# A change to a kernel

A Trainium2 kernel in raw Bass. Each change is traced through the code before it is run; then its result is given, and at the end why.

## The inputs

The reference program's inputs, by name, type and shape:

~~~text
x: float32 [32, 128, 256]
ctx_1024: float32 [32, 128, 256]
condB_tau: float32 [32]
fside_BxS2_0: float32 [32, 128]
condB_pt: float32 [32]
_lenS2: int32 [32]
L0_xcond_Wq: float32 [256, 256]
L0_xcond_bq: float32 [256]
L0_xcond_Wk: float32 [256, 256]
L0_xcond_bk: float32 [256]
L0_xcond_Wv: float32 [256, 256]
L0_xcond_bv: float32 [256]
L0_xcond_Wo: float32 [256, 256]
L0_xcond_bo: float32 [256]
L0_ffn_gate: float32 [256, 8]
L0_ffn_W1: float32 [8, 256, 1024]
L0_ffn_b1: float32 [8, 1024]
L0_ffn_W2: float32 [8, 1024, 256]
L0_ffn_b2: float32 [8, 256]
L0_ffn_Ws1: float32 [256, 1024]
L0_ffn_bs1: float32 [1024]
L0_ffn_Ws2: float32 [1024, 256]
L0_ffn_bs2: float32 [256]
L1_xcond_Wq: float32 [256, 256]
L1_xcond_bq: float32 [256]
L1_xcond_Wk: float32 [256, 256]
L1_xcond_bk: float32 [256]
L1_xcond_Wv: float32 [256, 256]
L1_xcond_bv: float32 [256]
L1_xcond_Wo: float32 [256, 256]
L1_xcond_bo: float32 [256]
L1_ffn_w_gate: float32 [1024, 256]
L1_ffn_w_up: float32 [1024, 256]
L1_ffn_w_down: float32 [256, 1024]
L2_xcond_W_a: float32 [256, 256]
L2_xcond_W_c: float32 [256, 512]
L2_ffn_bn_gamma: float32 [256]
L2_ffn_bn_beta: float32 [256]
L2_ffn_w_q: float32 [2048, 256]
L2_ffn_keys_p: float32 [8, 64, 2, 128]
L2_ffn_down: float32 [16384, 256]
L2_ffn_up: float32 [16384, 256]
L3_xcond_Wq: float32 [256, 256]
L3_xcond_bq: float32 [256]
L3_xcond_Wk: float32 [256, 256]
L3_xcond_bk: float32 [256]
L3_xcond_Wv: float32 [256, 256]
L3_xcond_bv: float32 [256]
L3_xcond_Wo: float32 [256, 256]
L3_xcond_bo: float32 [256]
L3_ffn_gate_w: float32 [8, 256]
L3_ffn_expert_w: float32 [8, 256, 256]
~~~

## The kernel

This version passes the check below. Parts that the changes do not touch are left out, as marked.

~~~python
from contextlib import ExitStack
import concourse.bass as bass
from concourse import mybir
ALU = mybir.AluOpType
ACT = mybir.ActivationFunctionType
F32 = mybir.dt.float32
BF16 = mybir.dt.bfloat16
F16 = mybir.dt.float16
I32 = mybir.dt.int32
U32 = mybir.dt.uint32
AX_X = mybir.AxisListType.X
P = 128
TILES = 32
D = 256
KC = D // P
# ... lines 16 to 18 left out
G = 4
GT = G * P
GROUPS = TILES // G
# ... lines 22 to 82 left out
def at_start(t, n):
    return isinstance(t, int) and t < n
# ... lines 85 to 92 left out
def is_last(g):
    return isinstance(g, int) and g == GROUPS - 1
def attention(nc, keep, tag, w, ctxT, following, load_first=False, integers=None):
    with ExitStack() as ctx:
# ... lines 97 to 134 left out
        ps_m = bank("m")
# ... lines 136 to 141 left out
        k_full, k_taken, k_ready = sem("k_full"), sem("k_taken"), sem("k_ready")
        xn_ready, xt_full, xt_taken = sem("xn_ready"), sem("xt_full"), sem("xt_taken")
        q_full, q_taken = sem("q_full"), sem("q_taken")
        v_full, v_taken = sem("v_full"), sem("v_taken")
        s_full, max_ready, p_ready = sem("s_full"), sem("max_ready"), sem("p_ready")
        t_full, t_taken = sem("t_full"), sem("t_taken")
        o_full, den_ready, o_taken = sem("o_full"), sem("den_ready"), sem("o_taken")
        y_full, y_taken, tmp_ready, x_ready = sem("y_full"), sem("y_taken"), sem("tmp_ready"), sem("x_ready")
        row_link = sem("row_link")
        ctx_v = ctxT.rearrange("(k p) n -> p k n", p=P)
        block = ctx.enter_context(nc.Block())
        @block.sync
        def _(sp):
            def load(g):
                s = g % 2
                sp.dma_start(ctx_t[:, s, :, :], ctx_v[:, :, g * GT:(g + 1) * GT]).then_inc(ctx_loaded[s], 16)
                sp.dma_start(tau[:, s, :], keep["tau"][:, g * GT:(g + 1) * GT]).then_inc(ctx_loaded[s], 16)
                sp.dma_start(delta[:, s, :], keep["delta"][:, g * GT:(g + 1) * GT]).then_inc(ctx_loaded[s], 16)
            load(0)
            if load_first:
                w.load(sp)
            load(1)
            following.load(sp)
            for g in range(2, GROUPS):
                sp.wait_ge(v_full, 2 * (g - 2) + 2)
                sp.wait_ge(k_ready, KC * (g - 2) + KC)
                sp.wait_ge(delta_ready, g - 1)
                load(g)
        @block.scalar
        def _(act):
            def keys(g, c, src):
                n = g * KC + c
                act.wait_ge(k_full, n + 1)
                if not at_start(n, 2):
                    act.wait_ge(k_ready, n - 1)
                act.activation(kraw[:, c % 2, :], src, ACT.Identity, bias=bk[:, c:c + 1]).then_inc(k_taken, 1)
            def norm(g):
                for u in range(G):
                    t = g * G + u
                    ins = act.activation(xn[:, u:u + 1, :], X[:, t:t + 1, :], ACT.Identity,
                                         scale=rstd[:, t:t + 1], bias=nmr[:, t:t + 1])
                ins.then_inc(xn_ready, 1)
            def columns(g, n, src):
                act.wait_ge(xt_full, g * 2 + n + 1)
                act.activation(xnT[:, :, n * 256:(n + 1) * 256], src.rearrange("p (k n) -> p k n", k=KC),
                               ACT.Copy).then_inc(xt_taken, 1)
            def queries(g, s, c, src):
                act.wait_ge(q_full, g * KC + c + 1)
                for e in range(2):
                    ins = act.activation(qT[:, s, e, c, :], src, ACT.Identity, scale=marks[:, e:e + 1],
                                         bias=bq4[:, e, c:c + 1])
                ins.then_inc(q_taken, 1)
            def values(g, s, n, src):
                act.wait_ge(v_full, g * 2 + n + 1)
                pairs = v[:, s, n * HEADS:(n + 1) * HEADS, :].rearrange("p a (b e) -> p a b e", b=3)
                act.activation(pairs[:, :, 0:3:2, :], src.rearrange("p (a b e) -> p a b e", b=2, e=DK),
                               ACT.Copy).then_inc(v_taken, 1)
            def exps(t, j):
                act.wait_ge(t_full, t * 4 + j + 1)
                act.activation(pT[:, 4 * j:4 * j + 4, :], ps_t[j % 2][:, :].rearrange("p (h n) -> p h n", h=4),
                               ACT.Exp).then_inc(t_taken, 1)
            def outputs(t, parity):
                act.wait_ge(y_full, t + 1)
                if not at_start(t, 2):
                    act.wait_ge(x_ready, t - 1)
                act.activation(y[:, parity, :], ps_m[:, 0:D], ACT.Copy).then_inc(y_taken, 1)
            def group(g, s):
                more = not is_last(g)
# ... lines 210 to 238 stand in the diff
                        integers.rounded(act, 2 * (t - ROUND_FROM))
                        integers.rounded(act, 2 * (t - ROUND_FROM) + 1)
            act.activation(rstd[:, :], MV[:, :, 1], ACT.Sqrt, bias=keep["eps"][:, 0:1]).then_inc(rstd_sq, 1)
            w.wait(act)
            for c in range(KC):
                keys(0, c, s_banks[c])
            act.wait_ge(norm_ready, 1)
            norm(0)
            values(0, 0, 0, ps_o[:, :])
            values(0, 0, 1, ps_m[:, :])
            for n in range(2):
                columns(0, n, ps_t[n][:, :])
# ... lines 251 to 256 stand in the diff
        @block.gpsimd
        def _(pool):
            def split(g, s):
                link = Tally(delta_link, g, 5)
                if not at_start(g, 1):
                    pool.wait_ge(delta_ready, g)
                pool.wait_ge(ctx_loaded[s], (g - s) * 24 + 48)
                for n, part in enumerate((delta[:, s, :], rest[:, :])):
                    link.inc(pool.tensor_copy(piece[:, n, :], part))
                    pool.wait_ge(link.sem, link.base + link.n)
                    link.inc(pool.tensor_tensor(piece[:, 2 + n, :], piece[:, n, :],
                                                marks[:, 2 + n:3 + n].broadcast_to([P, GT]), ALU.mult))
                    pool.wait_ge(link.sem, link.base + link.n)
                    ins = pool.tensor_tensor(rest[:, :] if n == 0 else delta3[:, s, :], part, piece[:, 2 + n, :], ALU.add)
                    if n == 0:
                        link.inc(ins)
                        pool.wait_ge(link.sem, link.base + link.n)
                ins.then_inc(delta_ready, 1)
                link.close()
            def keys(g, s, c):
                pool.wait_ge(k_taken, g * KC + c + 1)
                pool.tensor_tensor(kT[:, s, c, :], kraw[:, c % 2, :], tau[:, s, :], ALU.mult).then_inc(k_ready, 1)
            def rows(t, parity):
                x = X[:, t:t + 1, :]
                if not at_start(t, 2):
                    pool.wait_ge(x_ready, t - 1)
                pool.tensor_tensor(tmp[:, parity:parity + 1, :], x,
                                   bo2[:, :].rearrange("p (a n) -> p a n", a=1), ALU.add).then_inc(tmp_ready, 1)
                pool.wait_ge(tmp_ready, t + 1)
                pool.wait_ge(y_taken, t + 1)
                pool.tensor_tensor(x, y[:, parity, :].rearrange("p (a n) -> p a n", a=1),
                                   tmp[:, parity:parity + 1, :], ALU.add).then_inc(x_ready, 1)
            def group(g, s):
# ... lines 290 to 301 stand in the diff
            for c in range(KC):
                keys(0, 0, c)
            pool.wait_ge(bo_taken, 1)
            groups(pool, group)
            for t in (TILES - 2, TILES - 1):
                rows(t, t % 2)
        @block.tensor
        def _(pe):
            def keys(g, s, c, dst):
                if c == 0:
                    pe.wait_ge(ctx_loaded[s], (g - s) * 24 + 48)
                for k in range(KC):
                    ins = pe.matmul(dst, wk[:, k, c * P:(c + 1) * P], ctx_t[:, s, k, :], start=(k == 0),
                                    stop=(k == KC - 1))
                ins.then_inc(k_full, 1)
            def columns(g, n, dst):
                pe.wait_ge(xn_ready, g + 1)
                for u in (2 * n, 2 * n + 1):
                    for k in range(KC):
                        at = k * 256 + (u % 2) * P
                        ins = pe.transpose(dst[:, at:at + P], xn[:, u, k * P:(k + 1) * P], ident[:, :])
                ins.then_inc(xt_full, 1)
            def queries(g, c, dst):
                pe.wait_ge(xt_taken, g * 2 + 2)
                for k in range(KC):
                    ins = pe.matmul(dst, wq[:, k, c * P:(c + 1) * P], xnT[:, k, :], start=(k == 0),
                                    stop=(k == KC - 1))
                ins.then_inc(q_full, 1)
            def values(s, n, dst):
                for u in range(2):
                    at = (2 * n + u) * P
                    for k in range(KC):
                        ins = pe.matmul(dst[:, u * D:(u + 1) * D], ctx_t[:, s, k, at:at + P], wv[:, k, :],
                                        start=(k == 0), stop=(k == KC - 1))
                ins.then_inc(v_full, 1)
            def scores(g, s, u):
                t = g * G + u
                if not at_start(t, 1):
                    pe.wait_ge(p_ready, t * 2)
                if u == 0:
                    pe.wait_ge(delta_ready, g + 1)
                    pe.wait_ge(q_taken, g * KC + KC)
                    pe.wait_ge(k_ready, g * KC + KC)
                at = slice(u * P, (u + 1) * P)
                for r in range(4):
                    row = slice(32 * r, 32 * r + 3)
                    each = delta3[row, s, at].rearrange("p (a n) -> p a n", a=1).broadcast_to([3, 4, P])
                    pe.matmul(ps_s[:, r, :, :], ones_h[row, :], each, start=True, stop=False, skip_group_check=True)
                for c in range(KC):
                    for e in range(2):
                        for r in range(4):
                            row = slice(32 * r, 32 * r + 32)
                            ins = pe.matmul(ps_s[:, r, 2 * c + e, :], qT[row, s, e, c, at], kT[row, s, c, at],
                                            start=False, stop=True, skip_group_check=True)
                ins.then_inc(s_full, 1)
            def turn_probs(t, parity, j):
                pe.wait_ge(p_ready, t * 2 + j // 2 + 1)
                if not (at_start(t, 1) and j < 2):
                    pe.wait_ge(t_taken, t * 4 + j - 1)
                for c in range(4):
                    ins = pe.transpose(ps_t[j % 2][:, c * P:(c + 1) * P], probs[:, parity, j, c, :], ident[:, :])
                ins.then_inc(t_full, 1)
            def weighted_values(g, s, u, j):
                t = g * G + u
                if j == 0:
                    if not at_start(t, 1):
                        pe.wait_ge(o_taken, t)
                    if u == 0:
                        pe.wait_ge(v_taken, g * 2 + 2)
                pe.wait_ge(t_taken, t * 4 + j + 1)
                at, half = j // 2 * P, j % 2 * DK
                for c in range(4):
                    pair = u * HEADS // 2 + 4 * (j // 2) + c
                    pe.matmul(ps_o[32 * c:32 * c + 32, at:at + P], v[:, s, pair, half:half + 32], pT[:, 4 * j + c, :],
                              start=(j == 0), stop=(j % 2 == 1), skip_group_check=True)
                for c in range(4):
                    ins = pe.matmul(ps_o[32 * c:32 * c + 32, D + at:D + at + P], ones[:, half:half + 32],
                                    pT[:, 4 * j + c, :], start=False, stop=(j % 2 == 1), skip_group_check=True)
                if j == 3:
                    ins.then_inc(o_full, 1)
            def output_rows(t, parity):
                pe.wait_ge(o_taken, t + 1)
# ... lines 384 to 452 stand in the diff
            pe.wait_ge(bvw_ready, 2)
            for k in range(KC):
                ins = pe.matmul(ps_m[:, 0:D], bvw[:, k, :], wo[:, k, :], start=(k == 0), stop=(k == KC - 1))
            ins.then_inc(bo_full, 1)
            values(0, 0, ps_o[:, :])
            pe.wait_ge(bo_taken, 1)
            values(0, 1, ps_m[:, :])
            for n in range(2):
                columns(0, n, ps_t[n][:, :])
            for c in range(KC):
                queries(0, c, s_banks[2 + c])
            pe.wait_ge(zero_ready, 4)
            scores(0, 0, 0)
            groups(pe, group)
            for t in (TILES - 2, TILES - 1):
                pe.wait_ge(y_taken, t)
                output_rows(t, t % 2)
        @block.vector
        def _(dve):
            def softmax(t, parity):
                dve.wait_ge(s_full, t + 1)
                halves = [ps_s[:, :, 2 * n:2 * n + 2, :] for n in range(2)]
                maxima = [mx[:, 8 * n:8 * n + 8].rearrange("p (r c) -> p r c", c=2) for n in range(2)]
                for n in range(2):
                    dve.tensor_reduce(maxima[n], halves[n], AX_X, ALU.max).then_inc(max_ready, 1)
                if not at_start(t, 2):
                    dve.wait_ge(t_full, t * 4 - 4)
                for n in range(2):
                    dve.wait_ge(max_ready, t * 2 + n + 1)
                    dve.tensor_tensor(probs[:, parity, 2 * n:2 * n + 2, :, :].rearrange("p c r n -> p r c n"), halves[n],
                                      mx[:, 8 * n:8 * n + 8].rearrange("p (r c a) -> p r c a", c=2, a=1).broadcast_to(
                                          [P, 4, 2, P]), ALU.subtract).then_inc(p_ready, 1)
            def divide(t, parity):
                dve.wait_ge(o_full, t + 1)
                dve.reciprocal(rden[:, :], ps_o[:, D:2 * D]).then_inc(den_ready, 1)
                if not at_start(t, 2):
                    dve.wait_ge(y_full, t - 1)
                dve.wait_ge(den_ready, t + 1)
                dve.tensor_tensor(oT[:, parity, :, :], ps_o[:, 0:D].rearrange("p (k n) -> p k n", k=KC),
                                  rden[:, :].rearrange("p (k n) -> p k n", k=KC), ALU.mult).then_inc(o_taken, 1)
            def row_stats(t):
                link = Tally(row_link, t, 2)
                dve.wait_ge(x_ready, t + 1)
                finish_rows(dve, keep, link, t, bst)
                link.close()
            def group(g, s):
                for u in range(G):
# ... lines 500 to 509 stand in the diff
                        integers.limited(dve, (t - ROUND_FROM - 5) // 4)
            dve.memset(v[:, :, :, DK:2 * DK], 0.0).then_inc(zero_ready, 1)
            ones_v = ones[:, :].rearrange("p (a b) -> p a b", a=3)
            dve.memset(ones_v[:, 1, :], 0.0).then_inc(zero_ready, 1)
            dve.memset(ones_v[:, 0:3:2, :], 1.0).then_inc(zero_ready, 1)
            dve.memset(ones_h[:, :], 1.0 / DK ** 0.5).then_inc(zero_ready, 1)
            w.wait(dve)
            for k in range(KC):
                dve.tensor_scalar(bvw[:, k, :], ident[:, :], 0.0, bv[:, k:k + 1], ALU.mult, ALU.add).then_inc(bvw_ready, 1)
            for e in range(2):
                ins = dve.tensor_scalar(bq4[:, e, :], bq[:, :], marks[:, e:e + 1], None, ALU.mult)
            ins.then_inc(bias_ready, 1)
            dve.wait_ge(rstd_sq, 1)
            dve.reciprocal(rstd[:, :], rstd[:, :]).then_inc(rstd_ready, 1)
            dve.wait_ge(rstd_ready, 1)
            dve.scalar_tensor_tensor(nmr[:, :], MV[:, :, 0], -1.0, rstd[:, :], ALU.mult, ALU.mult).then_inc(norm_ready, 1)
            dve.wait_ge(bo_full, 1)
            dve.tensor_tensor(bo2[:, :], ps_m[:, 0:D], bo[:, :], ALU.add).then_inc(bo_taken, 1)
            softmax(0, 0)
            groups(dve, group)
            divide(TILES - 1, (TILES - 1) % 2)
            for t in (TILES - 2, TILES - 1):
                row_stats(t)
INNER = 1024
ROUND = 12582912.0
TOTALS_AT = 4 * G + 1
ROUND_FROM = TOTALS_AT + 1
class BitWeights:
    names = ("gate", "up", "down")
    def __init__(self, nc, keep, w):
        self.stack = ExitStack()
        self.w = w
        self.raw = [w.at[n] for n in self.names]
        def sb(name, shape, dt=F32):
            return self.stack.enter_context(nc.sbuf_tensor(f"bq_{name}", shape, dt, side="right"))
        self.wb = {n: sb(n, [P, KC * INNER], BF16) for n in self.names}
        self.sized = sb("sized", [P, KC * INNER])
        self.ones = sb("ones", [P, P])
        self.asum = sb("asum", [P, 3])
        self.wmean = sb("wmean", [P, 4])
        self.wscale = sb("wscale", [P, 3])
        self.shift = sb("shift", [P, 2])
        self.consts, self.sums_ready, self.summed = (
            keep["semaphore"]("bq_consts"), keep["semaphore"]("bq_sums_ready"), keep["semaphore"]("bq_summed"))
        self.mean_link, self.scales_ready = keep["semaphore"]("bq_mean_link"), keep["semaphore"]("bq_scales_ready")
        self.shifted, self.whole, self.clipped = (
            keep["semaphore"]("bq_shifted"), keep["semaphore"]("bq_whole"), keep["semaphore"]("bq_clipped"))
    def constants(self, pool):
        pool.memset(self.ones[:, :], 1.0).then_inc(self.consts, 1)
        pool.memset(self.wmean[:, :], 0.0).then_inc(self.consts, 1)
        pool.memset(self.shift[:, 0:1], ROUND).then_inc(self.consts, 1)
        pool.memset(self.shift[:, 1:2], -ROUND).then_inc(self.consts, 1)
    def magnitudes(self, act, n):
        if n == 0:
            self.w.wait(act)
        else:
            act.wait_ge(self.sums_ready, n)
        act.activation(self.sized[:, :], self.raw[n][:, :], ACT.Abs,
                       accum_out=self.asum[:, n:n + 1]).then_inc(self.sums_ready, 1)
    def totals(self, pe, dst):
        pe.wait_ge(self.consts, 4)
        pe.wait_ge(self.sums_ready, 3)
        pe.matmul(dst, self.ones[:, :], self.asum[:, :], start=True, stop=True,
                  skip_group_check=True).then_inc(self.summed, 1)
    def scales(self, dve, src):
        dve.wait_ge(self.consts, 4)
        dve.wait_ge(self.summed, 1)
        dve.tensor_scalar(self.wmean[:, 0:3], src, 1.0 / (D * INNER), 1e-5, ALU.mult, ALU.max).then_inc(
            self.mean_link, 1)
        dve.wait_ge(self.mean_link, 1)
# ... lines 580 to 612 left out
def shared_ffn(nc, keep, w, probs, idx, row_dram, sum_dram, load_held, following):
# ... lines 614 to 618 left out
    with ExitStack() as ctx:
# ... lines 620 to 635 left out
        before = sb("before", [P, P])
# ... lines 637 to 730 left out
        def _(act):
            layer_norm_scale(act, None, keep, rstd, rstd_sq, rstd_done)
            w.wait(act)
            def columns(g):
                for i in range(2):
                    first.wait_full(act, g, f"xt{i}")
                    at = g * GT + i * 256
                    first.take(act.activation(xnT[:, :, at:at + 256],
                                              first.bank(f"xt{i}")[:, :].rearrange("p (k n) -> p k n", k=KC),
                                              ACT.Copy), f"xt{i}")
            columns(0)
            for g in range(GROUPS):
                for c in range(HCH):
# ... lines 744 to 746 left out
                    if g == 0 and c < GROUPS - 1:
                        columns(c + 1)
# ... lines 749 to 752 left out
        def _(pe):
# ... lines 754 to 756 left out
            def columns(g):
                for i in range(2):
                    first.claim(pe, g, f"xt{i}")
                    for u in (2 * i, 2 * i + 1):
                        pe.wait_ge(xn_ready, g * G + u + 1)
                        for k in range(KC):
                            at = k * 256 + (u % 2) * P
                            ins = pe.transpose(first.bank(f"xt{i}")[:, at:at + P], row[:, g % 2, u, k * P:(k + 1) * P],
                                               ident[:, :])
                    first.filled(ins)
# ... lines 767 to 797 left out
            columns(0)
            for i in range(2):
                first.wait_taken(pe, 0, f"xt{i}")
            for g in range(GROUPS):
                for c in range(HCH):
# ... lines 803 to 807 left out
                    if g == 0:
                        if c < GROUPS - 1:
                            columns(c + 1)
# ... lines 811 to 830 left out
        def _(dve):
            layer_norm_scale(None, dve, keep, rstd, rstd_sq, rstd_done)
            w.wait(dve)
            def norm(g):
                if g >= 2:
                    dve.wait_ge(row_stored[g % 2], g // 2 * 16)
                    first.wait_full(dve, g - 2, "xt1")
                for u in range(G):
                    t = g * G + u
                    dve.tensor_scalar(row[:, g % 2, u, :], X[:, t, :], MV[:, t, 0:1], rstd[:, t:t + 1], ALU.subtract,
                                      ALU.mult).then_inc(xn_ready, 1)
# ... lines 842 to 975 left out
            for g in range(GROUPS):
                norm(g)
# ... lines 978 to 998 left out
def routed_ffn(nc, keep, w, held, idx, row_dram, sum_dram):
    tag = "ro"
    with ExitStack() as ctx:
# ... lines 1002 to 1063 left out
        def _(act):
            def columns(e):
                for n in range(2):
                    first.wait_full(act, e, f"xt{n}")
                    first.take(act.activation(xnT[:, :, n * 256:(n + 1) * 256],
                                              first.bank(f"xt{n}")[:, :].rearrange("p (k n) -> p k n", k=KC),
                                              ACT.Copy), f"xt{n}")
            def turn(i, last):
                for s in range(2):
# ... lines 1073 to 1078 left out
                    if not (last and s == 1):
                        columns(e + 1)
            columns(0)
# ... lines 1082 to 1084 left out
        def _(pe):
            for r in (first, main):
                r.start_empty(pe)
            def columns(e, s, arrived):
                pe.wait_ge(gathered[s], arrived)
                for n in range(2):
                    first.claim(pe, e, f"xt{n}")
                    for u in (2 * n, 2 * n + 1):
                        for k in range(KC):
                            at = k * 256 + (u % 2) * P
                            ins = pe.transpose(first.bank(f"xt{n}")[:, at:at + P],
                                               row[:, s, u, k * P:(k + 1) * P], ident[:, :])
                    first.filled(ins)
            def turn(i, last):
                for s in range(2):
# ... lines 1100 to 1109 left out
                    for u in range(SLOTS):
# ... lines 1111 to 1117 left out
                        if u == 1 and not (last and s == 1):
                            columns(e + 1, 1 - s, (i + s + 1) * 16 * SLOTS)
            columns(0, 0, 16 * SLOTS)
# ... lines 1121 to 1153 left out
def bit_ffn(nc, keep, integers, following):
    tag = "bf"
    with ExitStack() as ctx:
# ... lines 1157 to 1161 left out
        wmean = integers.wmean
        wg = integers.wb["gate"][:, :].rearrange("p (k n) -> p k n", k=KC)
        wu = integers.wb["up"][:, :].rearrange("p (k n) -> p k n", k=KC)
        wd = integers.wb["down"][:, :].rearrange("p (k n) -> p k n", k=INNER // P)
        shift = integers.shift
# ... lines 1167 to 1192 left out
        def _(act):
            def norm(t):
                act.activation(xn[:, t % 2, :], X[:, t, :], ACT.Identity, scale=rstd[:, t:t + 1],
                               bias=nmr[:, t:t + 1]).then_inc(xn_ready, 1)
# ... lines 1197 to 1217 left out
            norm(0)
            norm(1)
# ... lines 1220 to 1222 left out
            norm(2)
            for t in range(TILES):
# ... lines 1225 to 1229 left out
                if t + 3 < TILES:
                    norm(t + 3)
                h_columns(t)
        @block.tensor
        def _(pe):
# ... lines 1235 to 1268 left out
            pe.wait_ge(integers.clipped, 3)
# ... lines 1270 to 1281 left out
        def _(dve):
# ... lines 1283 to 1323 left out
            for t in range(TILES):
                s, more = t % 2, t + 2 < TILES
# ... lines 1326 to 1335 left out
                if more:
# ... lines 1337 to 1350 left out
                if more:
# ... lines 1352 to 1361 left out
def windowed_attention(nc, keep, w, ctxT, following):
    tag = "wa"
    with ExitStack() as ctx:
# ... lines 1365 to 1417 left out
        def _(act):
# ... lines 1419 to 1430 left out
            def columns(g):
                if g >= 2:
                    ys.wait_full(act, g - 2, "y1")
                for n in range(2):
                    xt.wait_full(act, g, f"xt{n}")
                    xt.take(act.activation(xnT[:, g % 2, :, n * 256:(n + 1) * 256],
                                           xt.bank(f"xt{n}")[:, :].rearrange("p (k n) -> p k n", k=KC),
                                           ACT.Copy), f"xt{n}")
# ... lines 1439 to 1447 left out
            def exps(g):
                act.wait_ge(mx_ready, g + 1)
                for u in range(G):
                    act.activation(sc[:, u, :], sc[:, u, :], ACT.Exp, bias=mx[:, u:u + 1],
                                   accum_out=den[:, u:u + 1]).then_inc(exp_ready, 1)
# ... lines 1453 to 1462 left out
            columns(0)
# ... lines 1464 to 1466 left out
            exps(0)
            products(1)
            columns(1)
            distances(1)
            for g in range(GROUPS):
                turned_weights(g)
                if g + 1 < GROUPS:
                    exps(g + 1)
                tanhs(g)
                if g + 2 < GROUPS:
                    products(g + 2)
                    columns(g + 2)
                    distances(g + 2)
        @block.tensor
        def _(pe):
# ... lines 1482 to 1500 left out
            def columns(g):
                for n in range(2):
                    xt.claim(pe, g, f"xt{n}")
                    for u in (2 * n, 2 * n + 1):
                        pe.wait_ge(xn_ready, g * G + u + 1)
                        for k in range(KC):
                            at = k * 256 + (u % 2) * P
                            ins = pe.transpose(xt.bank(f"xt{n}")[:, at:at + P], xn[:, u, k * P:(k + 1) * P],
                                               ident[:, :])
                    xt.filled(ins)
# ... lines 1511 to 1543 left out
            columns(0)
            scores(0)
            products(1)
            columns(1)
            for g in range(GROUPS):
# ... lines 1549 to 1552 left out
                if g + 2 < GROUPS:
                    products(g + 2)
                    columns(g + 2)
        @block.vector
        def _(dve):
            def norm(g):
                if g >= 1:
                    xt.wait_full(dve, g - 1, "xt1")
                for u in range(G):
                    t = g * G + u
                    dve.tensor_scalar(xn[:, u:u + 1, :], X[:, t:t + 1, :], MV[:, t, 0:1],
                                      rstd[:, t:t + 1], ALU.subtract, ALU.mult).then_inc(xn_ready, 1)
# ... lines 1565 to 1612 left out
            norm(0)
# ... lines 1614 to 1622 left out
            norm(1)
# ... lines 1624 to 1626 left out
            for g in range(GROUPS):
                if g + 2 < GROUPS:
                    norm(g + 2)
# ... lines 1630 to 1637 left out
PK_HEADS = 8
PK_KEYS = 64
# ... lines 1640 to 1649 left out
PAIRS = TILES // 2
UNITS = ECH // 2
def product_key_experts(nc, keep, w, experts_w, x_dram):
    tag = "pk"
    with ExitStack() as ctx:
# ... lines 1655 to 1698 left out
        keys = act_h[:, 1, 2 * PK_HEADS:2 * PK_HEADS + 4, :].rearrange("p a (b c) -> p (a b) c", c=PK_KEYS)
# ... lines 1700 to 1730 left out
        def _(sp):
            for g in range(GROUPS):
# ... lines 1733 to 1735 left out
                if g == 1:
                    for dst, src in ((wq, w["wq"]), (keys, w["keys"]), (gamma[:, :], w["gamma"]),
# ... lines 1738 to 1767 left out
        def _(act):
# ... lines 1769 to 1772 left out
            def norm(t):
                for k in range(KC):
                    ins = act.activation(xb[:, t % 2, k, :], XT[:, t // 2, k, t % 2 * P:(t % 2 + 1) * P], ACT.Identity,
                                         scale=bn[:, k, 0:1], bias=bn[:, k, 1:2])
                ins.then_inc(xb_ready, 1)
            def columns(g):
                act.wait_ge(x_stored[g], 16)
                for n in range(2):
                    at = g * G + 2 * n
                    xt.wait_full(act, g, f"xt{n}")
                    xt.take(act.activation(X[:, at:at + 2, :].rearrange("p a n -> p (a n)"), xt.bank(f"xt{n}")[:, :],
                                           ACT.Copy), f"xt{n}")
            layer_norm_scale(act, None, keep, rstd, rstd_sq, None)
            for g in range(GROUPS):
                columns(g)
# ... lines 1788 to 1796 left out
            norm(0)
            for c in range(GROUPS - 1, UNITS):
                hidden(0, c)
            for t in range(TILES):
                p, s = t // 2, t % 2
                if t + 1 < TILES:
                    norm(t + 1)
# ... lines 1804 to 1813 left out
        def _(pe):
            for r in (sims, cols, tail, hid, wts, xt):
                r.start_empty(pe)
            def columns(g):
                for n in range(2):
                    xt.claim(pe, g, f"xt{n}")
                    for u in (2 * n, 2 * n + 1):
                        pe.wait_ge(xn_ready, g * G + u + 1)
                        for k in range(KC):
                            at = k * D + (u % 2) * P
                            ins = pe.transpose(xt.bank(f"xt{n}")[:, at:at + P], xn[:, u, k * P:(k + 1) * P],
                                               ident[:, :])
                    xt.filled(ins)
            def fold(k, half):
                if k == 0 and half == 0:
                    pe.wait_ge(w_loaded, 64)
                for c in range(half * PK_HEADS, (half + 1) * PK_HEADS):
                    at = (c % PK_HEADS) * PK_KEYS
                    ins = pe.matmul(ps_w[2 * k + half][:, at:at + PK_KEYS], wq[:, c, k * P:(k + 1) * P],
                                    keys[:, c, :], start=True, stop=True)
# ... lines 1834 to 1864 left out
            def tile(t):
                p, s = t // 2, t % 2
                more, ahead = t + 1 < TILES, p + 1 < PAIRS
                if more:
# ... lines 1869 to 1891 left out
                for c in range(ECH):
                    if more and c == PICKED_AT:
# ... lines 1894 to 1898 left out
            for g in range(GROUPS):
                columns(g)
# ... lines 1901 to 1914 left out
        def _(dve):
            PICK_LINKS, ROW_LINKS = 14, 2
            def norm(g):
                for u in range(G):
                    t = g * G + u
                    if g:
                        xt.wait_full(dve, g - 1, f"xt{u // 2}")
                    dve.tensor_scalar(xn[:, u, :], X[:, t, :], MV[:, t, 0:1], rstd[:, t:t + 1], ALU.subtract,
                                      ALU.mult).then_inc(xn_ready, 1)
# ... lines 1924 to 2014 left out
            def experts(t, s, more):
                dve.wait_ge(sigs_ready, t + 1)
                for b in range(HOT_BUFS - 1):
                    spread(t, b)
                    if b == 1 and not at_start(t, 1):
                        read_sums(t - 1)
                for b in range(NB):
# ... lines 2022 to 2026 left out
                    if more and b == 0:
# ... lines 2028 to 2040 left out
            def turn(i, last):
                for s in range(2):
                    t = i * 2 + s
                    more = not (last and s == 1)
                    experts(t, s, more)
                    if more:
                        picks(t + 1)
                    if not at_start(t, 1):
                        finish(t - 1)
            layer_norm_scale(None, dve, keep, rstd, rstd_sq, setup)
            for g in range(GROUPS):
                norm(g)
# ... lines 2053 to 2077 left out
def top2_experts(nc, keep, w, out):
    tag = "mo"
    with ExitStack() as ctx:
# ... lines 2081 to 2129 left out
        def _(act):
# ... lines 2131 to 2138 left out
            def turn(g, s, more):
                if more:
# ... lines 2141 to 2145 left out
        def _(pe):
# ... lines 2147 to 2149 left out
            def columns(g):
                for n in range(2):
                    first.claim(pe, g, f"xt{n}")
                    for u in (2 * n, 2 * n + 1):
                        pe.wait_ge(xn_ready, g * G + u + 1)
                        for k in range(KC):
                            at = k * 256 + (u % 2) * P
                            ins = pe.transpose(first.bank(f"xt{n}")[:, at:at + P], xn[:, u, k * P:(k + 1) * P],
                                               ident[:, :])
                    first.filled(ins)
# ... lines 2160 to 2170 left out
            def turn(g, s, more):
                for u in range(G):
                    if u == 1 and more:
                        columns(g + 1)
                    if u == 2 and more:
# ... lines 2176 to 2183 left out
            columns(0)
# ... lines 2185 to 2187 left out
        def _(dve):
# ... lines 2189 to 2191 left out
            def norm(g):
                if not (isinstance(g, int) and g == 0):
                    first.wait_full(dve, g - 1, "xt1")
                for u in range(G):
                    t = g * G + u
                    dve.tensor_scalar(xn[:, u:u + 1, :], X[:, t:t + 1, :], MV[:, t, 0:1],
                                      rstd[:, t:t + 1], ALU.subtract, ALU.mult).then_inc(xn_ready, 1)
# ... lines 2199 to 2237 left out
            def turn(g, s, more):
                link = Tally(sum_link, g, 4 * G)
                if more:
                    norm(g + 1)
                dve.wait_ge(stored, g * 16 + 16)
                for u in range(G):
                    t = g * G + u
                    if u == 2 and more:
# ... lines 2246 to 2262 left out
            norm(0)
            weights(0, 0)
            turns(dve, turn)
def build(nc, a, out):
    with ExitStack() as ctx:
# ... lines 2268 to 2348 left out
        integers = BitWeights(nc, keep, bit_w)
        attention(nc, keep, "a1", att_w, a["ctxT"], bit_w, integers=integers)
# ... lines 2351 to 2354 left out
        bit_ffn(nc, keep, integers, win_w)
        integers.free()
# ... lines 2357 to 2364 left out
        product_key_experts(nc, keep, {
            "wq": a["L2_w_q"].rearrange("(c p) n -> p c n", p=P), "keys": a["L2_keys"], "gamma": a["L2_gamma"],
# ... lines 2367 to 2429 left out
~~~

## The check

Each version is built for the chip and then run in the instruction-level simulator with its race detector on. The run must end, and the outputs must be finite and agree with the reference within bounds. A version can fail by a data race, a semaphore race, a deadlock, NaN or inf, wrong values, a read of memory that it has not written, or a refusal by the build. The simulator fills memory that was never written with NaN and refuses most reads of bytes that still belong to an earlier tile. The race detector takes semaphore waits and drains, with what follows from them, as order. Queue order serves between TensorE's matmuls and transposes, except in the row-tile case below; on another engine it does not order a compute instruction's write after an earlier compute instruction's read, whatever the distance. It also counts as data races, when nothing orders them, two engines on one PSUM bank and 32-partition quadrant, reads included; two matmuls from different row tiles of one tiling mode into one bank and quadrant; and two Pool instructions in which different Q7 cores both read or both write the same 16 partitions, the cores being counted from each operand's start partition. A wait on an engine's compute instruction covers its earlier compute instructions. Most reads of SBUF or PSUM bytes last written under another tensor's name are refused, padding included.

## Change 1, to the kernel above

~~~diff
--- before.py
+++ after.py
@@ -210,29 +210,28 @@
                 m = ps_m[:, :]
                 for u in range(G):
                     t = g * G + u
+                    if more and u == 0:
+                        columns(g + 1, 0, m)
+                    if more and u in (1, 2):
+                        keys(g + 1, u - 1, m)
+                    if more and u == 3:
+                        values(g + 1, 1 - s, 0, m)
+                    if more and t == 0:
+                        columns(g + 1, 1, m)
+                    exps(t, 0)
+                    exps(t, 1)
                     if not at_start(t, 2):
                         outputs(t - 2, u % 2)
-                    exps(t, 0)
-                    exps(t, 1)
-                    if more and u == 0:
-                        keys(g + 1, 0, m)
-                    if more and u == 1:
-                        columns(g + 1, 0, m)
-                    if more and u == 2:
-                        queries(g + 1, 1 - s, 0, m)
-                    if more and u == 3:
-                        values(g + 1, 1 - s, 0, m)
                     exps(t, 2)
                     exps(t, 3)
-                    if more and u == 0:
-                        keys(g + 1, 1, m)
-                        norm(g + 1)
-                    if more and u == 1:
+                    if more and u == 0 and t:
                         columns(g + 1, 1, m)
-                    if more and u == 2:
-                        queries(g + 1, 1 - s, 1, m)
+                    if more and u in (1, 2):
+                        queries(g + 1, 1 - s, u - 1, m)
                     if more and u == 3:
                         values(g + 1, 1 - s, 1, m)
+                        if g + 2 < GROUPS:
+                            norm(g + 2)
                     if integers and g == 3 and u < 3:
                         integers.magnitudes(act, u)
                     if integers and 0 <= t - ROUND_FROM < 12:
@@ -251,6 +250,7 @@
             act.wait_ge(bias_ready, 1)
             for c in range(KC):
                 queries(0, 0, c, s_banks[2 + c])
+            norm(1)
             groups(act, group)
             for t in (TILES - 2, TILES - 1):
                 outputs(t, t % 2)
@@ -290,12 +290,12 @@
                 more = not is_last(g)
                 for u in range(G):
                     t = g * G + u
+                    if more and u in (1, 2):
+                        keys(g + 1, 1 - s, u - 1)
                     if not at_start(t, 2):
                         rows(t - 2, u % 2)
                     if more and u == 0:
-                        keys(g + 1, 1 - s, 0)
                         split(g + 1, 1 - s)
-                        keys(g + 1, 1 - s, 1)
             if integers:
                 integers.constants(pool)
             split(0, 0)
@@ -384,69 +384,72 @@
                 for k in range(KC):
                     ins = pe.matmul(ps_m[:, 0:D], oT[:, parity, k, :], wo[:, k, :], start=(k == 0), stop=(k == KC - 1))
                 ins.then_inc(y_full, 1)
-            def m_after_y(t):
+            def first_filler(g, s, u, m):
+                if u == 0:
+                    pe.wait_ge(v_taken, g * 2 + 2)
+                    columns(g + 1, 0, m)
+                elif u == 1:
+                    pe.wait_ge(xt_taken, g * 2 + 4)
+                    keys(g + 1, 1 - s, 0, m)
+                elif u == 2:
+                    pe.wait_ge(q_taken, g * KC + KC + 1)
+                    keys(g + 1, 1 - s, 1, m)
+                else:
+                    pe.wait_ge(q_taken, g * KC + 2 * KC)
+                    values(1 - s, 0, m)
+            def after_first_filler(g, u):
+                if u == 0:
+                    pe.wait_ge(xt_taken, g * 2 + 3)
+                elif u == 3:
+                    pe.wait_ge(v_taken, g * 2 + 3)
+                else:
+                    pe.wait_ge(k_taken, g * KC + KC + u)
+            def second_filler(g, s, u, m):
+                t = g * G + u
                 if at_start(t, 2):
-                    pe.wait_ge(v_taken, 2)
-                    if t == 1:
-                        pe.wait_ge(k_taken, 2 * KC)
+                    after_first_filler(g, u)
                 else:
                     pe.wait_ge(y_taken, t - 1)
+                if u == 0:
+                    columns(g + 1, 1, m)
+                elif u == 3:
+                    values(1 - s, 1, m)
+                else:
+                    queries(g + 1, u - 1, m)
             def group(g, s):
                 more = not is_last(g)
                 m = ps_m[:, :]
                 for u in range(G):
                     t = g * G + u
-                    if not at_start(t, 2):
-                        if u == 0:
-                            pe.wait_ge(v_taken, g * 2 + 2)
-                        elif not more:
-                            pe.wait_ge(y_taken, t - 2)
-                        elif u == 1:
-                            pe.wait_ge(k_taken, g * KC + 2 * KC)
-                        elif u == 2:
-                            pe.wait_ge(xt_taken, g * 2 + 4)
-                        else:
-                            pe.wait_ge(q_taken, g * KC + 2 * KC)
-                        output_rows(t - 2, u % 2)
+                    if t == 0:
+                        first_filler(g, s, u, m)
+                        second_filler(g, s, u, m)
                     if u < G - 1:
                         scores(g, s, u + 1)
                     elif more:
                         scores(g + 1, 1 - s, 0)
-                    if integers and t == TOTALS_AT:
-                        m_after_y(t)
-                        integers.totals(pe, ps_m[:, D:D + 3])
+                    if more and t:
+                        first_filler(g, s, u, m)
                     turn_probs(t, u % 2, 0)
                     turn_probs(t, u % 2, 1)
+                    if not at_start(t, 2):
+                        if more:
+                            after_first_filler(g, u)
+                        elif u == 0:
+                            pe.wait_ge(v_taken, g * 2 + 2)
+                        else:
+                            pe.wait_ge(y_taken, t - 2)
+                        output_rows(t - 2, u % 2)
+                    if integers and t == TOTALS_AT:
+                        integers.totals(pe, ps_m[:, D:D + 3])
+                    turn_probs(t, u % 2, 2)
+                    turn_probs(t, u % 2, 3)
                     if integers and t == TOTALS_AT:
                         pe.wait_ge(integers.mean_link, 1)
-                    if more:
-                        m_after_y(t)
-                        if u == 0:
-                            keys(g + 1, 1 - s, 0, m)
-                        elif u == 1:
-                            columns(g + 1, 0, m)
-                        elif u == 2:
-                            queries(g + 1, 0, m)
-                        else:
-                            values(1 - s, 0, m)
-                    turn_probs(t, u % 2, 2)
-                    turn_probs(t, u % 2, 3)
-                    weighted_values(g, s, u, 0)
-                    weighted_values(g, s, u, 1)
-                    if more and u == 0:
-                        pe.wait_ge(k_taken, g * KC + KC + 1)
-                        keys(g + 1, 1 - s, 1, m)
-                    if more and u == 1:
-                        pe.wait_ge(xt_taken, g * 2 + 3)
-                        columns(g + 1, 1, m)
-                    if more and u == 2:
-                        pe.wait_ge(q_taken, g * KC + KC + 1)
-                        queries(g + 1, 1, m)
-                    if more and u == 3:
-                        pe.wait_ge(v_taken, g * 2 + 3)
-                        values(1 - s, 1, m)
-                    weighted_values(g, s, u, 2)
-                    weighted_values(g, s, u, 3)
+                    if more and t:
+                        second_filler(g, s, u, m)
+                    for j in range(4):
+                        weighted_values(g, s, u, j)
             w.wait(pe)
             for c in range(KC):
                 keys(0, 0, c, s_banks[c])
@@ -500,10 +503,10 @@
                     t = g * G + u
                     if not at_start(t, 1):
                         divide(t - 1, (u + 1) % 2)
+                    if not (is_last(g) and u == G - 1):
+                        softmax(t + 1, (u + 1) % 2)
                     if integers and t == TOTALS_AT:
                         integers.scales(dve, ps_m[:, D:D + 3])
-                    if not (is_last(g) and u == G - 1):
-                        softmax(t + 1, (u + 1) % 2)
                     if not at_start(t, 2):
                         row_stats(t - 2)
                     if integers and t >= ROUND_FROM + 5 and (t - ROUND_FROM - 5) % 4 == 0:
~~~

### Trace

1. Hunks.
- ACT `group`: readers of `ps_m` are reordered: `columns` at u=0, `keys`/`queries` at u=1,2, `values` at u=3, `outputs` after `exps(t,1)`. `norm(g+2)` moves to u=3. Touches `ps_m`, `xn`, `xnT`, `kraw`, `qT`, `v`, `y`.
- ACT prologue: adds `norm(1)`; writes `xn`, increments `xn_ready`.
- Pool `group`: `keys(g+1,..,u-1)` moves to u=1,2, ahead of `rows`. Touches `kT`, `kraw`, `tau`, `k_ready`.
- PE `group`: `first_filler`/`second_filler` replace `m_after_y`; `output_rows` and `totals` move after `turn_probs(t,..,1)`; all `weighted_values` move to the end.
- DVE `group`: `scales` moves after `softmax(t+1)`.

2. Does `norm(1)` overwrite `xn` while PE still transposes group 0? ACT has run `columns(0,1,..)` before it, which waits `xt_full >= 2`, so both PE reads are complete. For `norm(g+2)` at u=3, ACT waited `xt_full >= (g+1)*2+2` at u=0 of the same group. `xn_ready` counts: norm(0)=1, norm(1)=2, norm(g+2)=g+3; PE `columns(g+1)` needs g+2. The guard `g + 2 < GROUPS` ends at norm(7), giving 8, which `columns(7)` needs. Counts agree.

3. Does `norm(g+2)` read rows of `X` that Pool `rows` rewrites? Group 2 rows are t=8..11, read in group 0. `rows(8)` waits `y_taken >= 9`, from ACT `outputs(8)`, a later ACT instruction, so the wait covers the read. The reads are ordered before the writes.

4. `ps_m` at t=0. `first_filler` waits `v_taken >= 2` (ACT's prologue read `values(0,0,1,ps_m)`), and `bo_taken` was waited in the prologue. `columns(1,0)` gives `xt_full`=3; ACT reads, `xt_taken`=3; `second_filler` waits `xt_taken >= 3`, `columns(1,1)` gives 4; ACT reads it before `exps(0,0)` through `t == 0`. ACT's write of `xnT` against PE `queries(0)`: the prologue `queries(0,0,1)` waited `q_full >= 2`. Nothing open here.

5. t=1: `first_filler` waits `xt_taken >= 4`, `keys(1,1,0)` gives `k_full`=3; ACT waits `k_full >= 3`, `k_ready >= 1`, gives `k_taken`=3. `second_filler` with `at_start(1,2)` waits `k_taken >= 0+2+1 = 3`, then `queries(1,0)` gives `q_full`=3; ACT waits 3, `q_taken`=3.
t=2: waits `q_taken >= 3`; `keys(1,1,1)`, `k_taken`=4; `after_first_filler` waits 4; `output_rows(0)`, `y_full`=1; `outputs(0)`, `y_taken`=1; `second_filler` waits `y_taken >= 1`; `queries(1,1)`, `q_taken`=4.
t=3: `scores(1,1,0)` waits `q_taken >= 4`, `k_ready >= 4`, `delta_ready >= 2`; `first_filler` waits `q_taken >= 4`; `values(1,0)`, `v_taken`=3; `after_first_filler` waits 3; `output_rows(1)`; waits `y_taken >= 2`; `values(1,1)`, `v_taken`=4.
t=4: waits `v_taken >= 4`, `columns(2,0)`, `xt_taken`=5 = 1*2+3; `output_rows(2)`; `y_taken >= 3`; `columns(2,1)`, 6 = 1*2+4 at t=5. Every write of `ps_m` traced here follows the previous reader's increment.

6. Last group, g=7: u=0 waits `v_taken >= 16`, reached by `values(7,..,1)` in group 6. u=1..3 wait `y_taken >= t-2`: t=29 needs 27, from `outputs(26)` at t=28. The tail waits `y_taken >= 30` for t=30, from `outputs(29)` at t=31. Consistent.

7. `totals` at t=17 (g=4, u=1). The removed `m_after_y(t)` waited `y_taken >= t-1 = 16` before `totals`. The new order on PE is: wait `k_taken`, `output_rows(15)` writing `ps_m[:, 0:D]` and raising `y_full` to 16, then `totals` writing `ps_m[:, D:D + 3]` with waits only on `consts >= 4` and `sums_ready >= 3`. `sums_ready` reaches 3 in group 3, at `magnitudes(act, 2)`, t=14, long before.
ACT `outputs(15)` waits `y_full >= 16` and `x_ready >= 14`, then reads `ps_m[:, 0:D]`. Is that read ordered with the `totals` matmul? The increment of `y_full` sits on the last matmul of `output_rows`, which precedes `totals`, so ACT's wait does not cover `totals`. In the other direction PE has waited `y_taken` only to 15 (t=16, `second_filler`); its wait for 16 comes in `second_filler` after `turn_probs(17,..,3)`, past `totals`. `t_taken` waits before `totals`: `turn_probs(17,..,1)` needs 68, the `exps(16,3)`, which precedes `outputs(15)` on ACT. No order exists in either direction.
Same bank? `ps_m = bank("m")` is used as a 512-column destination by `values` (`u * D:(u + 1) * D`, u=0,1), 2 KiB of fp32, so columns 0..255 and 256..258 share it. Both accesses span all 128 partitions: `ones[:, :]` is [P,P], `y` is read on all partitions. The Trainium skill, "PSUM — Partial Sum Buffer", states that two engines on one bank and quadrant collide even at disjoint columns. The check counts this pair as a data race.

8. The DVE read in `scales` of `ps_m[:, D:D + 3]` waits `summed >= 1` and `consts`. Before the change, `summed` implied `y_taken >= 16`. Now the chain is examined: DVE at t=17 runs `divide(16)` (`o_full >= 17`, PE work of t=16) and `softmax(18)` (`s_full >= 19`, `scores` at t=17, ahead of `output_rows(15)`; `t_full >= 68`). None of these follows `outputs(15)`. So DVE's read and ACT's read of the same bank are also unordered, a second race of the same kind. The later write `queries(5,0)` is guarded by `mean_link >= 1` and `y_taken >= 16`.

9. Deadlock before t=17? Pool order: t=0 `split(1)`, t=1 `keys(1,1,0)` needing `k_taken` 3, t=2 `keys(1,1,1)` needing 4, then `rows(0)` needing `y_taken` 1. ACT `keys` for n=4 at t=5 needs `k_ready >= 3`, given at t=1. ACT `outputs(t-2)` needs `x_ready >= t-3`, from `rows(t-4)` at Pool step t-2. PE `turn_probs(t,..,2)` needs `exps(t,0)`, which on ACT follows only the first filler's reader. `output_rows(t-2)` needs `o_taken >= t-1`, from `divide(t-2)` at DVE step t-1, needing `o_full` from PE step t-2. `scores(t+1)` needs `p_ready >= 2(t+1)` from `softmax(t)`. SP `load(2)` needs `v_full` 2, `k_ready` 2, `delta_ready` 1, all from the prologue; `load(3)` needs `k_ready` 4 and `v_full` 4 by t=3, ahead of `split(3)` at t=8. No cycle appears.

10. Other buffers. `pT`: `exps(t,j)` rewrites slot j after `weighted_values(t-1,j)`; it waits `t_full` from `turn_probs(t,j)`, later on PE than all of step t-1, so the reads are covered. `kT[:, 1-s]` and `qT[:, 1-s]` are rewritten at u=1,2 after `k_full`/`q_full` from PE instructions later than the last `scores` of group g-1. `v[:, 1-s]` is rewritten at u=3 after `v_full`, past group g-1's `weighted_values`. These close on the quoted waits.

11. Weighing. Counts and waits run without a hang through t=16. Only calls with `integers` reach `totals`, and `build` makes one (`"a1"`). There, the `totals` matmul and ACT's `outputs(15)` touch bank `ps_m` with no semaphore between them, on every schedule as the detector reckons order; the `scales` read adds a second pair. The forecast is a data race, a PSUM bank conflict at t=17.

Verdict before the run: it fails with a data race (chance of passing: 4 in 100).

### Result

The version failed with a data race.

~~~text
PsumBankConflict: PSUM bank conflict (core 0): Activation READ(a1_ps_m) and the earlier PE WRITE(a1_ps_m) both use PSUM bank 7, partitions 0-31, and nothing orders them: the earlier instruction is PE instruction #5039 and engine Activation is only synchronized with PE instructions through #5038.
Prior Instruction I-10656 :  PE Matmult wait:S[bq_sums_ready]>=3 out=[dt.float32@a1_ps_m_set+256:[[512, 128], [1, 3]]] in=[dt.float32@bq_asum_set:[[3, 128], [1, 3]], dt.float32@bq_ones_set:[[128, 128], [1, 128]]] start_tensor_calc=True stop_tensor_calc=True tile_size=(128, 128) tile_position=(0, 0)  update:S[bq_summed]++1
Current Instruction I-8351 : ACT Activation wait:S[a1_x_ready]>=14 out=[dt.float32@a1_y_set+256:[[512, 128], [1, 256]]] in=[dt.float32@a1_ps_m_set:[[512, 128], [1, 256]], 0, 1, 0] func=ActivationFunctionType.Copy  update:S[a1_y_taken]++1
~~~

## Trying a fix

Step 7 found this: `outputs(15)`, instruction I-8351, reads bank 7 while totals matmul #5039 is unordered; ACT's wait reaches only #5038. Removing `m_after_y(t)` lost the wait. PE must wait for `y_taken` 16 before `totals`; through `summed` that also orders step 8's DVE read.

~~~diff
--- before.py
+++ after.py
@@ -442,4 +442,5 @@
                         output_rows(t - 2, u % 2)
                     if integers and t == TOTALS_AT:
+                        pe.wait_ge(y_taken, t - 1)
                         integers.totals(pe, ps_m[:, D:D + 3])
                     turn_probs(t, u % 2, 2)
~~~

At t=17 `y_taken` reaches 16 once `outputs(15)` has read the bank. It needs `y_full` 16 and `x_ready` 14, plus `exps(17, 0)` and `exps(17, 1)`, all fed by PE work before the new wait, so no cycle closes. `mean_link` then holds the next `ps_m` write behind `scales`. The remaining risk is a fault after t=17 or in the left-out `groups` that this conflict hid; the counts checked leave none visible. Chance of passing: 85 in 100.

The patched version passed the check.

The run confirms that the patched version passes; it was not run on a chip. The patch cures the fault: the added wait orders `outputs(15)` before the `totals` matmul, and through `summed` before the `scales` read. It gives up one overlap at t=17, since `turn_probs(17, 1, 2)` and `turn_probs(17, 1, 3)` now queue behind that ACT read. The forecast's worry about left-out `groups` did not show.

## Why change 1 failed

The deciding rule is in the check and in the Trainium skill, "PSUM — Partial Sum Buffer": two engines on one bank and quadrant collide even at disjoint columns. The page reports a collision error and mostly wrong data for a colliding reader, so on a chip an overlap of the two can raise that error and spoil the read. Before the change, the wait inside `m_after_y(t)` kept `totals` behind the ACT read.

The trace in hindsight. The forecast was right, and step 7 decided it. Step 7 has one slip of wording: `outputs` writes `y`, and what it reads on all partitions is `ps_m[:, 0:D]`. The single bank in step 7 rested on the left-out `bank` helper and was inferred from the 512 columns that `values` writes; the message confirms it. Step 8's pair, `scales` against `outputs(15)`, is not reported, since the check stopped earlier; no run tested it alone. Step 9 says that `exps(t, 0)` follows only the first filler's reader on ACT; at t=0 it also follows the second filler's reader, `columns(1, 1, m)`, as step 4 has it, and no cycle comes of that. The patched version keeps the rest of the reordering, and its pass supports the conclusions of steps 2 to 6, 9 and 10 for the simulator.

To carry over. When a matmul into spare columns of a shared PSUM bank is moved, check that semaphores order it, one way or the other, against each access by another engine to that bank in the quadrants that the matmul writes, even at disjoint columns. A reader's wait on an earlier matmul does not cover a matmul issued after it.
